# A change to a kernel

A Trainium2 kernel in raw Bass. Each change is traced through the code before it is run; then its result is given, and at the end why.

## The inputs

From the reference program:

~~~python
kernel_name = 'mk_adaln_d2_jaxref_r4_bd8e20'
~~~

The reference program's inputs, by name, type and shape:

~~~text
L0_attn_x: float32 [4, 1024, 256]
L0_attn_Wq: float32 [256, 256]
L0_attn_bq: float32 [256]
L0_attn_Wk: float32 [256, 256]
L0_attn_bk: float32 [256]
L0_attn_Wv: float32 [256, 256]
L0_attn_bv: float32 [256]
L0_attn_Wbeta: float32 [16, 256]
L0_attn_bbeta: float32 [16]
L0_attn_Wo: float32 [256, 256]
L0_attn_bo: float32 [256]
L0_attn_wq_conv: float32 [256, 4]
L0_attn_bq_conv: float32 [256]
L0_attn_wk_conv: float32 [256, 4]
L0_attn_bk_conv: float32 [256]
L0_attn_wv_conv: float32 [256, 4]
L0_attn_bv_conv: float32 [256]
L0_attn_norm_w: float32 [16]
L0_ffn_router_w: float32 [256, 16]
L0_ffn_wg_r: float32 [16, 256, 64]
L0_ffn_wu_r: float32 [16, 256, 64]
L0_ffn_wd_r: float32 [16, 64, 256]
L0_ffn_wg_s: float32 [2, 256, 128]
L0_ffn_wu_s: float32 [2, 256, 128]
L0_ffn_wd_s: float32 [2, 128, 256]
L0_c: float32 [4, 256]
L0_wmod: float32 [256, 1536]
L1_attn_W_in: float32 [256, 256]
L1_attn_b_in: float32 [256]
L1_attn_W_qkva: float32 [2048, 256]
L1_attn_b_qkva: float32 [2048]
L1_attn_W_y: float32 [256, 512]
L1_attn_b_y: float32 [256]
L1_attn_W_out: float32 [256, 256]
L1_attn_b_out: float32 [256]
L1_attn_h0_re: float32 [8, 32, 32]
L1_attn_h0_im: float32 [8, 32, 32]
L1_ffn_uzman_embeddings: float32 [8, 256]
L1_ffn_W1: float32 [8, 256, 1024]
L1_ffn_b1: float32 [8, 1024]
L1_ffn_W2: float32 [8, 1024, 256]
L1_ffn_b2: float32 [8, 256]
L1_ffn_onbellek_durumu: float32 [8]
L1_c: float32 [4, 256]
L1_wmod: float32 [256, 1536]
~~~

## The kernel

This version passes the check below. Parts that the changes do not touch are left out, as marked.

~~~python
from contextlib import ExitStack
import numpy as np
import concourse.bass as bass
from concourse import mybir
F32 = mybir.dt.float32
I32 = mybir.dt.int32
U32 = mybir.dt.uint32
ALU = mybir.AluOpType
ACT = mybir.ActivationFunctionType
AX = mybir.AxisListType
P = 128
B, L, D = 4, 1024, 256
KC = D // P
SEG = 128
NSEG = L // SEG
NT = B * SEG
H0, HD0, TAPS = 16, 16, 4
PAST = TAPS - 1
HC = P // HD0
E0, MID0, SHARED0 = 16, 64, 256
TILES0 = (E0 * MID0 + SHARED0) // P
SHARED_TILES = SHARED0 // P
ROUTED0 = TILES0 - SHARED_TILES
DOWN0 = [(0, 4), (4, 8), (8, 10)]
H1, HD1 = 8, 32
HG = 2
HP = 4
LEVELS = 7
INNER = 5
STEPS = LEVELS + 1
BLK = 32
E1, MID1 = 8, 1024
HT1 = MID1 // P
T1 = 2 * P
REGION = B * L + T1
TILES1 = (2 * B * L + E1 * (T1 - 1)) // T1
SLOT = 1024
SLOTS = 5
UP0_AT, DOWN0_AT = 0, TILES0 // 2
V_AT = DOWN0_AT + len(DOWN0)
QKA_AT = V_AT + 1
Y_AT = QKA_AT + 3
EXPERT_AT = Y_AT + 1
EXPERT_LOADS = [(w, e, half) for e in range(E1) for w in range(2) for half in range(2)]
LOADS = EXPERT_AT + len(EXPERT_LOADS)
STRIDE = 4096
CH = 32
ARENA = 22528
NCH = SEG // CH
SUB_STEPS = (1, 11, 14, 17, 19, 21, 22, 23, 24, 29)
GRAM_BANKS = [(4, 5, 0, 1), (2, 3, 6, 7)]
COLS = {}
def column_layout():
    at = 0
    for name, n in (("bqkv", 6), ("bqkv_conv", 6), ("w_conv", 24), ("norm_w", 1), ("bbeta", 1),
                    ("b_in", 2), ("b_qka", 12), ("b_y", 2), ("b1", E1 * HT1)):
        COLS[name] = (at, n)
        at += n
    return at
NCOLS = column_layout()
CONSTS = {}
def const_layout():
    at = 0
    for name, n in (("ident", P), ("ones16", P), ("ones", P), ("head_of", HP), ("rev16", 16), ("rev8", 8),
                    ("up8", 8), ("masks", LEVELS * 64), ("sel", ROUTED0 * P)):
        CONSTS[name] = (at, n)
        at += n
    return at
NCONST = const_layout()
ROWS = {"bo": (0, D), "b_out": (D, D), "b_v": (2 * D, 512), "cache": (2 * D + 512, E1)}
NROWS = 2 * D + 512 + E1
class Signal:
    def __init__(self, handle, stride):
        self.handle, self.stride, self.count = handle, stride, 0
def build(nc, ins, out):
    with ExitStack() as ctx:
        def sb(name, shape, dt=F32):
            return ctx.enter_context(nc.sbuf_tensor(name, shape, dt))
# ... lines 79 to 94 left out
        before = sb("before", [P, P])
# ... lines 96 to 107 left out
        def col(name, i=0):
            return cols[:, COLS[name][0] + i:COLS[name][0] + i + 1]
        def const(name):
            a, n = CONSTS[name]
            if a > CONSTS["masks"][0]:
                a -= LEVELS * 64
            return consts[:, a:a + n]
        def row(name):
            a, n = ROWS[name]
            return rows[:, a:a + n]
        ident = const("ident")
        sel = const("sel")[0:E0].rearrange("p (c j) -> p c j", c=ROUTED0)
        X = sb("X", [P, B, D])
# ... lines 121 to 130 left out
        VK = sb("VK", [P, 2, B, D])
        Kp = sb("Kp", [P, KC, B, P])
        NA = sb("NA", [P, 2, H0, B, CH])
# ... lines 134 to 143 left out
        def carve(offset, shape):
            n = int(np.prod(shape[1:]))
            flat = arena[0:shape[0], offset:offset + n]
            assert offset + n <= ARENA, (offset, n)
            names = "abcdef"[:len(shape) - 1]
            view = flat if len(shape) == 2 else flat.rearrange(
                f"p ({' '.join(names)}) -> p {' '.join(names)}",
                **{k: v for k, v in zip(names, shape[1:])})
            return view, offset + n
# ... lines 153 to 163 left out
        Nsub, _ = carve(14000, [P, 2, CH, CH])
        sub_prod, _ = carve(16048, [P, 2, CH * CH])
        XX, _ = carve(14000, [P, 2, NCH, H0, HD0])
        WT, _ = carve(16048, [P, KC, NCH, SEG])
        Zc, _ = carve(17072, [P, KC, NCH, P])
        Osq, _ = carve(18096, [P, KC, B, HC, HD0])
        Usub, _ = carve(20480, [P, 2, CH, CH])
# ... lines 171 to 188 left out
        def level_table(hg, lev, r=slice(0, 2)):
            n = NT >> lev
            return TTs[hg][:, r] if lev == 0 else wide_T[:, r, NT - 2 * n:NT - n]
# ... lines 192 to 218 left out
        bank = [ctx.enter_context(nc.psum_tensor(f"bank{i}", [P, 512], F32)) for i in range(8)]
        signals = []
        def signal(name, stride=STRIDE):
            s = Signal(ctx.enter_context(nc.semaphore(name)), stride)
            signals.append(s)
            return s
# ... lines 225 to 234 left out
        passed = signal("passed")
        x_in = signal("x_in", 16)
        x_next_in = signal("x_next_in", 32)
        x_out = signal("x_out", 16)
        ring_in = [signal(f"ring_in{i}", 16 * len(range(i, EXPERT_AT, SLOTS))) for i in range(SLOTS)]
        h_out = signal("h_out", 16 * 2 * B)
        n_out = signal("n_out", 16)
        n_in = signal("n_in", 16 * 2)
        u_out = signal("u_out", 16)
        u_in = signal("u_in", 16 * NCH)
        dve_step = signal("dve_step")
        ln_var_ok = signal("ln_var_ok")
        xn_ok = signal("xn_ok")
        px_free = signal("px_free")
        conv_ok = signal("conv_ok")
        kp_ok = signal("kp_ok")
        na_ok = signal("na_ok")
        sub_ok = signal("sub_ok")
        z_ok = signal("z_ok")
        s_ok = signal("s_ok")
        o_var = signal("o_var")
        on_ok = signal("on_ok")
        logit_sub = signal("logit_sub")
        comb_ok = signal("comb_ok")
        comb_copied = signal("comb_copied")
        hid0_ok = signal("hid0_ok")
        res_taken = signal("res_taken")
        x_done = signal("x_done")
        mag_ok = signal("mag_ok")
        k_neg = signal("k_neg")
        v3_ok = signal("v3_ok")
        a_ok = signal("a_ok")
        q_ready = signal("q_ready")
        masked = signal("masked")
        state_ok = signal("state_ok")
        hsq_ok = signal("hsq_ok")
        rt_var = signal("rt_var")
# ... lines 272 to 332 left out
        zeroed = signal("zeroed")
# ... lines 334 to 353 left out
        def up(s, who=None):
            s.count += 1
            if who is not None:
                last[who] = s
            return s.handle, 1
        def up16(s):
            s.count += 16
            return s.handle, 16
        def top_up(eng, mine):
            for s in mine:
                assert s.count <= s.stride
                if s.count < s.stride:
                    eng.sem_inc(s.handle, s.stride - s.count)
                s.count = 0
        def turns(eng, turn):
            turn(-1, False, True)
            with eng.Fori(0, NSEG - 1) as seg:
                turn(seg, True, True)
            turn(NSEG - 1, True, False)
        n_d = nc.dram_tensor("n_d", (NCH, CH, H0 * B, CH), F32, kind="Internal").ap()
        u_d = nc.dram_tensor("u_d", (2, H0 * B, 2, CH, CH), F32, kind="Internal").ap()
        h_d = nc.dram_tensor("h_d", (E1 * REGION + T1, D), F32, kind="Internal").ap()
        y_d = nc.dram_tensor("y_d", (TILES1 * T1, D), F32, kind="Internal").ap()
        x_d = nc.dram_tensor("x_d", (NSEG, P, B, D), F32, kind="Internal").ap()
# ... lines 378 to 380 left out
        TABLES = [(w_qkv, "w_qkv"), (w_beta, "w_beta"), (w_o, "w_o"), (w_router, "w_router"), (w_in, "w_in"),
# ... lines 382 to 389 left out
        def _(sp):
# ... lines 391 to 399 left out
            for g in range(HG):
                for b in range(B):
                    sp.dma_start(H3[:, g, b, 1:3], ins["h0"][:, g]).then_inc(tables_in.handle, 16)
            def turn(seg, rest, nxt):
                def at(s, k):
                    return s.handle, (seg + 1) * s.stride + k
                sp.wait_ge(started.handle, (seg + 1) * 4 + 4)
                sp.sem_inc(seg_open.handle, 1)
                def load_next():
                    src = x_seg[bass.ds(seg + 2, 1)] if rest else x_seg[1:2]
                    sp.dma_start(X_next, src.rearrange("a p b d -> (a p) b d")).then_inc(*up16(x_next_in))
                if not rest:
                    sp.dma_start(X_next, x_seg[0:1].rearrange("a p b d -> (a p) b d")).then_inc(*up16(x_next_in))
                    sp.wait_ge(*at(xn_ok, 1))
                    load_next()
                def load(n):
# ... lines 416 to 430 left out
                if rest:
                    here = x_seg[bass.ds(seg, 1)] if nxt else x_seg[NSEG - 1:NSEG]
                    sp.wait_ge(x_out.handle, (seg + 1) * x_out.stride)
                    sp.dma_start(X[:, :, :], here.rearrange("a p b d -> (a p) b d")).then_inc(*up16(x_in))
                    for n in range(SLOTS):
                        load(n)
                if nxt:
                    sp.wait_ge(*at(na_ok, 16))
                    sp.dma_start(n_d.rearrange("c s g t -> (c s) (g t)"),
                                 NA[:, 0].rearrange("p h b t -> p (h b t)")).then_inc(*up16(n_out))
                    sp.wait_ge(*at(n_out, 16))
                    for half in range(2):
                        src = n_d[2 * half:2 * half + 2].rearrange("c s g t -> g (c s) t")
                        sp.dma_start(Nsub[64 * half:64 * half + 64].rearrange("p c s t -> p (c s) t"), src)\
                            .then_inc(*up16(n_in))
                if rest:
                    for n in range(SLOTS, EXPERT_AT):
                        load(n)
                if nxt:
                    sp.wait_ge(*at(sub_ok, 1))
                    sp.dma_start(u_d.rearrange("a g c s t -> (a g) (c s t)"),
                                 Usub.rearrange("p c s t -> p (c s t)")).then_inc(*up16(u_out))
                    sp.wait_ge(*at(u_out, 16))
                    for c in range(NCH):
# ... lines 455 to 470 left out
            TURNS = NSEG + 1
# ... lines 472 to 477 left out
            def load_w1(i):
                e = sp.value_load(plan_i[0:1, 0, i:i + 1], min_val=0, max_val=E1 - 1)
                both = ins["w_ring"][bass.ds(e * 4 + EXPERT_AT, 2)]
                sp.dma_start(w1[:, i % 2], both.rearrange("n p c -> p n c")).then_inc(*up16(w1_in[i % 2]))
                sp.dma_start(b1[:, i % 2], ins["cols"][:, bass.ds(e * HT1 + COLS["b1"][0], HT1)])\
                    .then_inc(*up16(w1_in[i % 2]))
            def load_w2(i):
                e = sp.value_load(plan_i[0:1, 0, i:i + 1], min_val=0, max_val=E1 - 1)
                both = ins["w_ring"][bass.ds(e * 4 + EXPERT_AT + 2, 2)]
                sp.dma_start(w2[:, i % 2], both.rearrange("n p c -> p n c")).then_inc(*up16(w2_in[i % 2]))
                sp.dma_start(b2[:, i % 2], ins["b2"][bass.ds(e, 1)].rearrange("a d -> (a d)").partition_broadcast(P))\
                    .then_inc(*up16(w2_in[i % 2]))
            def load_rows(i):
                r = sp.value_load(plan_i[0:1, 1, i:i + 1], min_val=0, max_val=E1 * REGION)
                sp.dma_start(h_rows[:, i % 2], h_d[bass.ds(r, T1)].rearrange("(j p) d -> p j d", p=P))\
                    .then_inc(*up16(rows_in[i % 2]))
            def store_rows(i):
                sp.dma_start(y_d[i * T1:(i + 1) * T1].rearrange("(j p) d -> p j d", p=P), y_rows[:, i % 2])\
                    .then_inc(*up16(y_out[i % 2]))
# ... lines 497 to 528 left out
        def _(act):
            me = "act"
            NTAB = 16 * (len(TABLES) + 6 + HG * B)
# ... lines 532 to 538 left out
            def turn(seg, rest, nxt):
                def at(s, k):
                    return s.handle, (seg + 1) * s.stride + k
                def settle():
                    s = last[me]
                    act.wait_ge(s.handle, (seg + 1) * s.stride + s.count)
                act.wait_ge(seg_open.handle, seg + 2)
                def norm_root(n):
                    act.wait_ge(*at(ln_var_ok, n + 1))
                    act.activation(ln_std[:, :], ln_var[:, :], ACT.Sqrt).then_inc(*up(ln_root, me))
                def norm_modulate(n, blk, which):
                    act.wait_ge(*at(ln_tr, n + 1))
                    for k in range(KC):
                        for b in range(B):
                            ins_ = act.activation(hT[:, k, b, :], bank[k][:, b * SEG:(b + 1) * SEG], ACT.Identity,
                                                  bias=shift_scale[:, blk, which, k, b:b + 1],
                                                  scale=shift_scale[:, blk, which + 1, k, b:b + 1])
                    ins_.then_inc(*up(hT_ok, me))
                def layer_norm(n, blk, which):
                    norm_root(n)
                    norm_modulate(n, blk, which)
                def delta_state():
                    act.wait_ge(*at(tx_mm, 1))
                    for j in range(NCH):
                        act.activation(XX[:, :, j].rearrange("p x h e -> p h x e"),
                                       bank[4 + j][:, :].rearrange("p (h x e) -> p h x e", h=H0, x=2), ACT.Copy)\
                            .then_inc(*up(xx_ok, me))
                    for k in range(KC):
                        act.wait_ge(*at(wt_mm, k + 1))
                        act.activation(WT[:, k].rearrange("p j t -> p (j t)"), bank[6 + k][:, :], ACT.Copy)\
                            .then_inc(*up(wt_ok, me))
                def delta_out():
                    act.wait_ge(*at(az_mm, 1))
                    for k in range(KC):
                        act.activation(Osq[:, k].rearrange("p b h e -> p (b h e)"), bank[4 + k][:, :], ACT.Square)\
                            .then_inc(*up(o_sq, me))
                    act.wait_ge(*at(o_var, 1))
                    act.activation(o_sum[:, 2], o_sum[:, 1], ACT.Sqrt).then_inc(*up(root, me))
                    for k in range(KC):
                        act.wait_ge(*at(ot_mm, k + 1))
                        act.activation(oT[:, k].rearrange("p b t -> p (b t)"), bank[2 + k][:, :], ACT.Copy)\
                            .then_inc(*up(ot_ok, me))
                if rest:
                    norm_root(0)
                if nxt:
# ... lines 584 to 597 left out
                    for z, src in enumerate((Kc, Qc[:, :, :, :])):
                        act.wait_ge(*at(conv_ok, z + 1))
                        for k in range(KC):
                            act.activation(sq[:, z, k], src[:, k], ACT.Square).then_inc(*up(sq_ok, me))
# ... lines 602 to 624 left out
                if rest:
# ... lines 626 to 639 left out
                    def mag_sqrt(hg):
                        act.wait_ge(*at(mag_ok, hg + 1))
                        act.activation(t2[:, 0], t1[:, 0], ACT.Sqrt).then_inc(*up(mag_root, me))
# ... lines 643 to 673 left out
                    for hg in range(HG):
                        act.wait_ge(*at(zeroed, 2))
                        for h in range(HP):
                            for r in range(2):
                                act.activation(Hx[32 * h:32 * h + 32, :, r, h],
                                               H3[32 * h:32 * h + 32, hg, :, 1 - r:3 - r]
                                               .rearrange("p b r e -> p b (r e)"), ACT.Copy)\
                                   .then_inc(*up(hx_ok, me))
                        act.wait_ge(*at(zeroed, 3))
                        lay_far(hg)
                        if hg + 1 < HG:
# ... lines 685 to 732 left out
        def _(dve):
            me = "dve"
            NTAB = 16 * (len(TABLES) + 6 + HG * B)
            steps = [0]
            def once(ins_):
                steps[0] += 1
                ins_.then_inc(mod_rows_taken.handle, 1)
                dve.wait_ge(mod_rows_taken.handle, steps[0])
# ... lines 741 to 752 left out
            dve.tensor_tensor(c_wide, c_wide, silu_c[:, :, :, :].rearrange("p a k b -> p (a k b)").unsqueeze(2)
                              .to_broadcast([P, 2 * KC * B, P]), ALU.mult).then_inc(emb_sq.handle, 1)
            dve.wait_ge(mod_cols.handle, 1)
            once(dve.tensor_copy(shift_scale[:, :, :, :, :].rearrange("p a w k b -> p (a w k b)"), bank[0][:, 0:64]))
# ... lines 757 to 793 left out
            def turn(seg, rest, nxt):
                def at(s, k):
                    return s.handle, (seg + 1) * s.stride + k
                def settle():
                    s = last[me]
                    dve.wait_ge(s.handle, (seg + 1) * s.stride + s.count)
                def step(ins_):
                    ins_.then_inc(*up(dve_step, me))
                    settle()
                def norm_sums(n, rows_=X):
# ... lines 804 to 813 left out
                    step(ins_)
                    dve.tensor_scalar(ln_var[:, :], ln_mv[:, :, 1], 1e-5, None, ALU.add).then_inc(*up(ln_var_ok, me))
                def norm_rows(n, rows_=X):
                    dve.wait_ge(*at(ln_root, n + 1))
                    step(dve.reciprocal(ln_rstd[:, :], ln_std[:, :]))
                    for b in range(B):
                        ins_ = dve.tensor_scalar(xn[:, b, :], rows_[:, b, :], ln_mv[:, b, 0:1], ln_rstd[:, b:b + 1],
                                                 ALU.subtract, ALU.mult)
                    ins_.then_inc(*up(xn_ok, me))
                def layer_norm(n, rows_=X):
                    norm_sums(n, rows_)
                    norm_rows(n, rows_)
                def residual(n, banks, blk, which, bias):
                    for j in range(2):
                        two = slice(2 * j, 2 * j + 2)
                        dve.wait_ge(*at(res, 2 * n + j + 1))
                        y = bank[banks[j]][:, :].rearrange("p (b d) -> p b d", b=2)
                        g = gates[:, blk, which, two]
                        if bias is None:
                            step(dve.tensor_tensor(xn[:, two], y, g, ALU.mult))
                        else:
                            step(dve.tensor_tensor(xn[:, two], y, row(bias).unsqueeze(1).to_broadcast([P, 2, D]),
                                                   ALU.add))
                            step(dve.tensor_tensor(xn[:, two], xn[:, two], g, ALU.mult))
                        dve.tensor_tensor(X[:, two], X[:, two], xn[:, two], ALU.add).then_inc(*up(x_done, me))
                dve.wait_ge(seg_open.handle, seg + 2)
                def flat4(v):
                    return v.rearrange("p k b h -> p (k b h)")
                def substitute(first, end):
                    for t in range(first, end):
                        part = sub_prod[:, :, 0:t * t].rearrange("p c (j s) -> p c j s", s=t)
                        step(dve.tensor_tensor(part, Usub[:, :, 0:t, 0:t],
                                               Nsub[:, :, t, 0:t].unsqueeze(2).to_broadcast([P, 2, t, t]), ALU.mult))
                        step(dve.tensor_reduce(Usub[:, :, 0:t, t], part, AX.X, ALU.add))
                def chunk(c):
                    q = slice(CH * c, CH * c + CH)
                    for k in range(KC):
                        dve.wait_ge(*at(ws_mm, KC * c + k + 1))
                        dve.tensor_tensor(Zc[q, k].rearrange("p j (h e) -> p j h e", e=HD0),
                                          XX[q, 0, :, k * HC:(k + 1) * HC],
                                          bank[2 + k][q, :].rearrange("p (j h e) -> p j h e", j=NCH, e=HD0), ALU.subtract)\
                           .then_inc(*up(z_ok, me))
                    for k in range(KC):
                        dve.wait_ge(*at(su_mm, KC * c + k + 1))
                        step(dve.tensor_tensor(S_add[:, k], bank[6 + k][:, :].rearrange("p (b j) -> p b j", b=B),
                                               const("ones16").unsqueeze(1).to_broadcast([P, B, P]), ALU.mult))
                        dve.tensor_tensor(S0[:, k], S0[:, k], S_add[:, k], ALU.add).then_inc(*up(s_ok, me))
                def delta_out():
                    dve.wait_ge(*at(o_sq, KC))
                    rq = flat4(norms[:, 1])
                    total, var, root_, f = [flat4(o_sum[:, i]) for i in range(4)]
                    step(dve.tensor_reduce(total, Osq.rearrange("p k b h e -> p (k b h) e"), AX.X, ALU.add))
                    step(dve.tensor_tensor(f, rq, rq, ALU.mult))
                    step(dve.tensor_tensor(total, total, f, ALU.mult))
                    dve.tensor_scalar(var, total, 1.0 / HD0, 1e-6, ALU.mult, ALU.add).then_inc(*up(o_var, me))
                    dve.wait_ge(*at(root, 2))
                    step(dve.reciprocal(f, root_))
                    step(dve.tensor_tensor(f, f, rq, ALU.mult))
                    for k in range(KC):
                        dve.tensor_tensor(On[:, k].rearrange("p b h e -> p (b h) e"),
                                          bank[4 + k][:, :].rearrange("p (g e) -> p g e", e=HD0),
                                          o_sum[:, 3, k].rearrange("p b h -> p (b h)").unsqueeze(2)
                                          .to_broadcast([P, B * HC, HD0]), ALU.mult).then_inc(*up(on_ok, me))
                if nxt:
                    if not rest:
# ... lines 879 to 883 left out
                if nxt:
                    for z in range(3):
# ... lines 886 to 888 left out
                        for i in range(TAPS):
                            for k in range(KC):
# ... lines 891 to 896 left out
                                else:
                                    dve.wait_ge(*at(dve_step, dve_step.count - 1))
                                    ins_ = dve.scalar_tensor_tensor(y, PX[:, k, :, i:i + SEG], col("w_conv", 4 * n + i),
                                                                    y, ALU.mult, ALU.add)
                                ins_.then_inc(*up(dve_step, me))
                        settle()
                        for k in range(KC):
                            n = z * KC + k
                            dve.tensor_copy(past[:, n], PX[:, k, :, SEG:]).then_inc(*up(px_free, me))
                        dve.sem_inc(*up(conv_ok))
                    dve.wait_ge(*at(root, 1))
# ... lines 908 to 916 left out
                    for k in range(KC):
                        dve.tensor_tensor(Kp[:, k].rearrange("p b (h d) -> p b h d", d=HD0),
                                          VK[:, 1, :, k * P:(k + 1) * P].rearrange("p b (h d) -> p b h d", d=HD0),
                                          beta_n[:, k].unsqueeze(3).to_broadcast([P, B, HC, HD0]), ALU.mult)\
                           .then_inc(*up(kp_ok, me))
                    for k in range(KC):
                        for g in range(4):
                            dve.wait_ge(*at(gram_mm, k + 1))
                            for x in range(2):
                                dve.tensor_tensor(NA[:, x, k * HC + 2 * g:k * HC + 2 * g + 2],
                                                  bank[GRAM_BANKS[k][g]][:, :]
                                                  .rearrange("p (b x e t) -> p x e b t", b=B, x=2, e=2)[:, x],
                                                  causal[:, x].unsqueeze(1).unsqueeze(1).to_broadcast([P, 2, B, CH]), ALU.mult)\
                                   .then_inc(*up(na_ok, me))
                if rest:
                    def wide(v, n):
                        return v.unsqueeze(2).to_broadcast([P, B, n])
                    def pick(best, hot, scores, tie, rev, s1, s2, m):
                        n = rev.shape[-1]
                        step(dve.tensor_reduce(best, scores, AX.X, ALU.max))
                        step(dve.tensor_tensor(s1, scores, wide(best, n), ALU.is_equal))
                        if tie is not None:
                            step(dve.tensor_scalar(s1, s1, 1e30, -1e30, ALU.mult, ALU.add))
                            step(dve.tensor_tensor(s1, s1, tie, ALU.add))
                            step(dve.tensor_reduce(m, s1, AX.X, ALU.max))
                            step(dve.tensor_tensor(s1, s1, wide(m, n), ALU.is_equal))
                        step(dve.tensor_tensor(s2, s1, rev.unsqueeze(1).to_broadcast([P, B, n]), ALU.mult))
                        step(dve.tensor_reduce(m, s2, AX.X, ALU.max))
                        step(dve.tensor_tensor(hot, s2, wide(m, n), ALU.is_equal))
                    def hidden_tile(i):
                        h = hid0[:, i].rearrange("p b t -> p (b t)")
                        dve.wait_ge(*at(sg_ok, i + 1))
                        dve.wait_ge(*at(up_mm, i + 1))
                        ins_ = dve.tensor_tensor(h, sg0[:, i % 2].rearrange("p b t -> p (b t)"),
                                                 bank[3 * (i % 2) + 1][:, :], ALU.mult)
                        if i >= SHARED_TILES:
                            step(ins_)
                            ins_ = dve.tensor_tensor(h, h, bank[3 * (i % 2) + 2][:, :], ALU.mult)
                        ins_.then_inc(*up(hid0_ok, me))
# ... lines 956 to 968 left out
                    pick(sm[:, 5], lg[:, 7], lg[:, 6], None, const("rev16"), lg[:, 4], lg[:, 5], sm[:, 4])
                    hidden_tile(1)
                    step(dve.tensor_tensor(sm[:, 6], sm[:, 3], sm[:, 5], ALU.add))
                    step(dve.tensor_scalar(sm[:, 6], sm[:, 6], 1e-9, None, ALU.add))
                    step(dve.reciprocal(sm[:, 7], sm[:, 6]))
                    step(dve.tensor_tensor(lg[:, 8], lg[:, 3], lg[:, 7], ALU.add))
                    step(dve.tensor_tensor(lg[:, 8], lg[:, 8], lg[:, 2], ALU.mult))
                    dve.tensor_tensor(lg[:, 9], lg[:, 8], wide(sm[:, 7], E0), ALU.mult).then_inc(*up(comb_ok, me))
                    dve.wait_ge(*at(comb_tr, 1))
                    dve.tensor_copy(combT[:, :, :].rearrange("p b t -> p (b t)"), bank[6][0:E0, :])\
                       .then_inc(*up(comb_copied, me))
                    if nxt:
                        dve.wait_ge(*at(n_in, n_in.stride))
                    for i in range(SHARED_TILES, TILES0):
                        hidden_tile(i)
                        if nxt and i + 1 < TILES0:
                            substitute(*SUB_STEPS[i - SHARED_TILES:i - SHARED_TILES + 2])
                    if nxt:
                        substitute(*SUB_STEPS[ROUTED0:ROUTED0 + 2])
                    residual(1, (6, 7), 0, 1, None)
                    layer_norm(1)
                    if nxt:
                        substitute(SUB_STEPS[-1], CH)
                        dve.sem_inc(*up(sub_ok))
                    def values():
                        for b in range(B):
                            dve.wait_ge(*at(v_mm, b + 1))
                            step(dve.tensor_tensor(V3[:, b, :, 1:3, :].rearrange("p h r e -> p h (r e)"),
                                                   bank[4 + b][:, :].rearrange("p (h j) -> p h j", h=H1),
                                                   row("b_v").rearrange("p (h j) -> p h j", h=H1), ALU.add))
                            dve.tensor_scalar(V3[:, b, :, 0, :], V3[:, b, :, 2, :], -1.0, None, ALU.mult)\
                               .then_inc(*up(v3_ok, me))
                    flat = "p r b t -> p r (b t)"
                    def twice(v):
                        return v.unsqueeze(1).to_broadcast([P, 2, v.shape[-1]])
                    def take_scores(hg, k):
                        width = BLK if k == 0 else BLK // 2
# ... lines 1006 to 1033 left out
                    for hg in range(HG):
# ... lines 1035 to 1059 left out
                        else:
                            dve.wait_ge(*at(zeroed, 1))
                        dve.sem_inc(passed.handle, 1)
                        take_scores(hg, 0)
                        settle()
                        for lev in range(LEVELS):
# ... lines 1066 to 1073 left out
                            def over(v):
                                return v.unsqueeze(1).unsqueeze(3).to_broadcast([P, 2, B * nb, m])
                            def tmp(t):
                                return t[:, :, 0:NT // 2].rearrange("p r (n m) -> p r n m", m=m)
                            q_hi = Q3[:, 1:3].rearrange(half, two=2, m=m)[:, :, :, 1]
                            q_lo = Q3[:, 0:2].rearrange(half, two=2, m=m)[:, :, :, 1]
                            dve.tensor_tensor(tmp(t1), q_hi, over(Tb[:, 0]), ALU.mult).then_inc(*up(dve_step, me))
                            dve.tensor_tensor(tmp(t2), q_lo, over(Tb[:, 1]), ALU.mult).then_inc(*up(dve_step, me))
                            dve.tensor_tensor(ta, w[:, :, :, 0], twice(w[:, 0, :, 1]), ALU.mult).then_inc(*up(dve_step, me))
                            step(dve.tensor_tensor(tb, w[:, :, :, 0], twice(w[:, 1, :, 1]), ALU.mult))
                            dve.tensor_tensor(wider[:, 0], ta[:, 0], tb[:, 1], ALU.subtract)
# ... lines 1085 to 1087 left out
                            if lev == 0:
                                dve.wait_ge(*at(plane_ok, 6 * hg + 6))
                                dve.sem_inc(passed.handle, 1)
                            dve.tensor_tensor(tmp(u1), kk, over(Ta[:, 0]), ALU.mult).then_inc(*up(dve_step, me))
                            dve.tensor_tensor(tmp(u2), kk, over(Ta[:, 1]), ALU.mult).then_inc(*up(dve_step, me))
                            if hg and lev == 0:
                                state_step(hg - 1)
# ... lines 1095 to 1126 left out
                    def flat2(v):
                        return v.rearrange("p b e -> p (b e)")
# ... lines 1129 to 1149 left out
                    step(dve.tensor_scalar(rs[:, 12], rs[:, 11], 1.0, None, ALU.add))
                    step(dve.reciprocal(rs[:, 13], rs[:, 12]))
                    step(dve.tensor_tensor(rs[:, 14], rs[:, 11], rs[:, 13], ALU.mult))
                    step(dve.tensor_copy(share[:, this].rearrange("p s k b -> p (s k b)"),
                                         rs[:, 13:15].rearrange("p k b -> p (k b)")))
                    step(dve.tensor_tensor(next_row[:, :], next_row[:, :], bank[6][:, B * E1:B * E1 + E1], ALU.add))
                    if nxt:
                        layer_norm(3, X_next)
                        delta_out()
                if nxt and not rest:
                    dve.wait_ge(*at(n_in, n_in.stride))
                    substitute(1, CH)
                    dve.sem_inc(*up(sub_ok))
                    layer_norm(1, X_next)
                    for c in range(NCH):
                        chunk(c)
                    delta_out()
                settle()
                top_up(dve, [dve_step, ln_var_ok, xn_ok, px_free, conv_ok, kp_ok, na_ok, sub_ok, z_ok, s_ok, o_var, on_ok,
                             logit_sub, comb_ok, comb_copied, hid0_ok, x_done, mag_ok, v3_ok, a_ok,
                             q_ready, masked, state_ok, hsq_ok, rt_var, rt_gap, hot_ok,
                             pos_ok, k_ready])
                dve.sem_inc(started.handle, 1)
            turns(dve, turn)
            planned = [0]
            def plan_step(ins_):
                planned[0] += 1
                ins_.then_inc(dve_step.handle, 1)
                dve.wait_ge(dve_step.handle, (NSEG + 1) * dve_step.stride + planned[0])
            dve.wait_ge(started.handle, 4 * (NSEG + 1) + 4)
            plan_step(dve.memset(zeros, 0.0))
            nums = plan[:, 0].rearrange("p (a i) -> p a i", i=TILES1)
            count, tiles, end = plan[:, 1, 0:E1], plan[:, 1, E1:2 * E1], plan[:, 1, 2 * E1:3 * E1]
            wide = plan[:, 2]
            expert, first, dummy, local, safe, h_row = [nums[:, a] for a in range(6)]
            shift, jump = plan[:, 1, 3 * E1:4 * E1], plan[:, 1, 4 * E1:5 * E1]
            plan_step(dve.tensor_tensor(count, next_row[:, :], region[:, :], ALU.subtract))
# ... lines 1187 to 1222 left out
            def columns(i):
                dve.wait_ge(turned.handle, i + 1)
                if i >= 2:
                    dve.wait_ge(h1_mm.handle, 4 * (i - 1))
                dve.tensor_copy(h_cols[:, i % 2].rearrange("p k t -> p (k t)"), bank[6 + i % 2][:, :]).then_inc(*up(cols_ok))
            for i in range(2):
                columns(i)
            for i in range(TILES1):
# ... lines 1231 to 1235 left out
                dve.tensor_tensor(y_rows[:, i % 2], bank[4 + i % 2][:, :].rearrange("p (j d) -> p j d", j=2),
                                  b2[:, i % 2].unsqueeze(1).to_broadcast([P, 2, D]), ALU.add).then_inc(*up(y_ok))
            for s in range(NSEG):
                dve.wait_ge(y_back[s % 3].handle, 16 * 2 * B * (s // 3 + 1))
# ... lines 1240 to 1249 left out
                plan_step(dve.tensor_tensor(m, m, gates[:, 1, 1], ALU.mult))
                dve.wait_ge(x_back[s % 3].handle, 16 * (s // 3 + 1))
                dve.tensor_tensor(m, m, x_of[:, s % 3], ALU.add).then_inc(*up(mixed_ok))
        @block.gpsimd
        def _(pool):
            me = "pool"
            pool.iota(apart, [[1, P]], base=0, channel_multiplier=-1).then_inc(numbered.handle, 1)
            pool.iota(counting, [[1, TILES1]], base=0, channel_multiplier=0).then_inc(numbered.handle, 1)
            for c in range(NCH):
                pool.wait_ge(numbered.handle, 2 + c)
                pool.iota(near[CH * c:CH * c + CH, :], [[1, CH]], base=0, channel_multiplier=-1).then_inc(numbered.handle, 1)
            pool.sem_inc(started.handle, 1)
            def turn(seg, rest, nxt):
                def at(s, k):
                    return s.handle, (seg + 1) * s.stride + k
                def settle():
                    s = last[me]
                    pool.wait_ge(s.handle, (seg + 1) * s.stride + s.count)
                if rest:
                    pool.wait_ge(*(at(sub_ok, 1) if nxt else at(ln_var_ok, 2)))
                    pool.sem_inc(passed.handle, 1)
                    pool.memset(near_score.rearrange("p h b r t -> p (h b r t)"), 0.0).then_inc(*up(zeroed, me))
                    pool.memset(Hx[:, :, :, :, :].rearrange("p b r h j -> p (b r h j)"), 0.0).then_inc(*up(zeroed, me))
                    pool.memset(score[:, :, :, :, :].rearrange("p h b r t -> p (h b r t)"), 0.0).then_inc(*up(zeroed, me))
                    settle()
                    pool.wait_ge(*at(h_tok_ok, 2))
                    pool.wait_ge(*at(pos_ok, 1))
                    pool.sem_inc(passed.handle, 1)
                    for k in range(2):
                        for b in range(B):
                            spot = bass.IndirectOffsetOnAxis(ap=pos_now[:, k * B + b:k * B + b + 1], axis=0)
                            pool.indirect_dma_start(out=h_d, out_offset=spot, in_=h_tok[:, b, :], in_offset=None)\
                                .then_inc(h_out.handle, 16)
                    pool.wait_ge(h_out.handle, (seg + 1) * h_out.stride)
                else:
                    pool.wait_ge(seg_open.handle, seg + 2)
                pool.sem_inc(passed.handle, 1)
                top_up(pool, [zeroed])
                pool.sem_inc(started.handle, 1)
            turns(pool, turn)
            pool.wait_ge(spots_ok.handle, 1)
            for s in range(2):
                pool.wait_ge(y_out[s].handle, 16 * len(range(s, TILES1, 2)))
            for s in range(NSEG):
                if s >= 3:
                    pool.wait_ge(mixed_ok.handle, s - 2)
                for k in range(2):
                    for b in range(B):
                        spot = bass.IndirectOffsetOnAxis(ap=y_at[:, s, k, b:b + 1], axis=0)
                        pool.indirect_dma_start(out=y_of[:, s % 3, k, b], out_offset=None, in_=y_d, in_offset=spot)\
                            .then_inc(*up16(y_back[s % 3]))
        @block.tensor
        def _(pe):
            NTAB = 16 * (len(TABLES) + 6 + HG * B)
            mm = pe.matmul
            pe.wait_ge(tables_in.handle, NTAB)
# ... lines 1306 to 1329 left out
            pe.sem_inc(started.handle, 1)
            def turn(seg, rest, nxt):
                def at(s, k):
                    return s.handle, (seg + 1) * s.stride + k
                def rhs(t, k):
                    return t[:, k].rearrange("p b t -> p (b t)")
                def turn_rows(n):
                    pe.wait_ge(*at(xn_ok, n + 1))
                    for k in range(KC):
                        for b in range(B):
                            i_ = pe.transpose(bank[k][:, b * SEG:(b + 1) * SEG], xn[:, b, k * P:(k + 1) * P], ident)
                    i_.then_inc(*up(ln_tr))
                def layer_norm(n):
                    turn_rows(n)
                    pe.wait_ge(*at(hT_ok, n + 1))
                def channels(dst, w, cols_, src, n=KC):
                    for k in range(n):
                        i_ = mm(dst, w[:, k, cols_], rhs(src, k), start=(k == 0), stop=(k == n - 1))
                    return i_
                def tokens(banks, src, w):
                    for j in range(2):
                        for i in range(2):
                            for k in range(KC):
                                i_ = mm(bank[banks[j]][:, i * D:(i + 1) * D], src[:, k, 2 * j + i, :], w[:, k, :],
                                        start=(k == 0), stop=(k == KC - 1))
                        i_.then_inc(*up(res))
                def delta_inputs():
                    for n in range(6):
# ... lines 1358 to 1360 left out
                        if n == 1:
# ... lines 1362 to 1368 left out
                            i_.then_inc(*up(beta_mm))
                    pe.wait_ge(*at(conv_ok, 1))
                    for b in range(B):
                        for k in range(KC):
# ... lines 1373 to 1384 left out
                    pe.wait_ge(*at(px_ok, 6))
                    pe.wait_ge(*at(conv_ok, 3))
                    for b in range(B):
                        for k in range(KC):
# ... lines 1389 to 1393 left out
                    for k in range(KC):
                        pe.wait_ge(*at(kp_ok, k + 1))
                        for b in range(B):
                            i_ = pe.transpose(bank[6 + k][:, b * SEG:(b + 1) * SEG], Kp[:, k, b, :], ident)
# ... lines 1398 to 1420 left out
                def delta_solve():
                    pe.wait_ge(*at(u_in, u_in.stride))
                    pe.wait_ge(*at(v_tok_ok, 2))
                    if rest:
# ... lines 1425 to 1440 left out
                def delta_chunks():
                    if rest:
                        pe.wait_ge(*at(h_tok_ok, 2))
                    for c in range(NCH):
                        q = slice(CH * c, CH * c + CH)
                        for k in range(KC):
                            pe.wait_ge(*at(wt_ok, KC))
                            if c:
                                pe.wait_ge(*at(s_ok, KC * (c - 1) + k + 1))
                            for j in range(NCH):
                                i_ = mm(bank[2 + k][q, j * P:(j + 1) * P], WT[:, k, j, q], S0[:, k, (j - c) % B, :],
# ... lines 1452 to 1457 left out
                        for k in range(KC):
                            pe.wait_ge(*at(z_ok, KC * c + k + 1))
                            for b in range(B):
                                i_ = mm(bank[6 + k][:, b * P:(b + 1) * P], Kp[q, k, b, :], Zc[q, k, (b + c) % NCH, :],
# ... lines 1462 to 1472 left out
                def delta_out():
                    for k in range(KC):
                        pe.wait_ge(*at(on_ok, k + 1))
                        for b in range(B):
                            i_ = pe.transpose(bank[2 + k][:, b * SEG:(b + 1) * SEG],
                                              On[:, k, b].rearrange("p h e -> p (h e)"), ident)
                        i_.then_inc(*up(ot_mm))
# ... lines 1480 to 1486 left out
                if rest:
                    if nxt:
                        pe.wait_ge(*at(na_ok, 16))
                    else:
                        pe.wait_ge(*at(x_done, 2))
# ... lines 1492 to 1497 left out
                    def slot(n):
                        pe.wait_ge(*at(ring_in[n % SLOTS], 16 * (n // SLOTS + 1)))
                        return ring[:, n % SLOTS, :]
                    def spread(i):
                        mm(bank[3 * (i % 2) + 2][:, :], sel[:, i - SHARED_TILES, :], combT[:, :, :].rearrange("e b t -> e (b t)"),
                           start=True, stop=True).then_inc(*up(up_mm))
                    def turn_weights(n, src, width):
                        for b in range(B):
                            i_ = pe.transpose(bank[6][0:width, b * SEG:(b + 1) * SEG], src[:, b, :], ident)
                        i_.then_inc(*up(comb_tr))
# ... lines 1508 to 1680 left out
            def turn_tile(i):
                pe.wait_ge(rows_in[i % 2].handle, 16 * (i // 2 + 1))
                if i >= 2:
                    pe.wait_ge(cols_ok.handle, i - 1)
                for k in range(KC):
                    for j in range(2):
                        i_ = pe.transpose(bank[6 + i % 2][:, k * T1 + j * P:k * T1 + (j + 1) * P],
                                          h_rows[:, i % 2, j, k * P:(k + 1) * P], ident)
                i_.then_inc(*up(turned))
            def hidden(i):
                pe.wait_ge(w1_in[i % 2].handle, 32 * (i // 2 + 1))
                pe.wait_ge(cols_ok.handle, i + 1)
                for t in range(HT1):
                    if i and t % 2 == 0:
                        pe.wait_ge(hid1_ok.handle, 4 * (i - 1) + t // 2 + 1)
                    for k in range(KC):
                        at_ = k * SLOT // KC + t % 4 * P
                        i_ = mm(bank[t // 2][:, (t % 2) * T1:(t % 2 + 1) * T1], w1[:, i % 2, t // 4, at_:at_ + P], h_cols[:, i % 2, k],
                                start=(k == 0), stop=(k == KC - 1))
                    if t % 2:
                        i_.then_inc(*up(h1_mm))
# ... lines 1702 to 1718 left out
INPUTS = {"x": (B, L + SEG, D), "w_qkv": (P, KC, 3 * D), "w_beta": (P, KC, H0), "w_o": (P, KC, D),
# ... lines 1720 to 1722 left out
def constants():
    t = np.zeros((P, NCONST), np.float32)
    def put(name, v):
        a, n = CONSTS[name]
        t[:v.shape[0], a:a + n] = v
# ... lines 1728 to 1732 left out
    put("rev16", np.tile(16.0 - np.arange(16), (P, 1)))
    put("rev8", np.tile(8.0 - np.arange(8), (P, 1)))
    put("up8", np.tile(1.0 + np.arange(8), (P, 1)))
# ... lines 1736 to 1745 left out
def kernel(**inputs):
# ... lines 1747 to 1749 left out
    def chunks(w):
        return w.reshape(-1, P, w.shape[-1]).transpose(1, 0, 2)
    def column(v):
        return v.reshape(-1, P).T
    def planes(w):
        v = w.reshape(HG, P, 4, 2, *w.shape[1:])
        return np.stack([v[g, :, c, r] for g in range(HG) for c in (3, 0, 1) for r in range(2)])
# ... lines 1757 to 1764 left out
    cols_ += [np.tile(a["L0_attn_norm_w"], P // HD0)[:, None], bbeta, column(a["L1_attn_b_in"]),
              planes(b_qkva).T, column(a["L1_attn_b_y"]), column(a["L1_ffn_b1"].reshape(-1))]
    h0 = np.stack([a["L1_attn_h0_re"], a["L1_attn_h0_im"]], 2).reshape(HG, P, 2, HD1).transpose(1, 0, 2, 3)
    def hidden_columns(shared, routed):
        both = [w.transpose(1, 0, 2).reshape(D, -1) for w in (shared, routed)]
        return np.concatenate(both, 1)
# ... lines 1771 to 1801 left out
    ins = {k: nc.dram_tensor(f"in_{k}", v.shape, mybir.dt.from_np(v.dtype), kind="ExternalInput").ap()
           for k, v in arrays.items()}
    out = nc.dram_tensor("out_x", (B, L, D), F32, kind="ExternalOutput").ap()
# ... lines 1805 to 1809 left out
~~~

## The check

Each version is built for the chip and then run in the instruction-level simulator with its race detector on. The run must end, and the outputs must be finite and agree with the reference within bounds. A version can fail by a data race, a semaphore race, a deadlock, NaN or inf, wrong values, a read of memory that it has not written, or a refusal by the build. The simulator fills memory that was never written with NaN and refuses most reads of bytes that still belong to an earlier tile.

## Change 1, to the kernel above

~~~diff
--- before.py
+++ after.py
@@ -47,7 +47,7 @@
 CH = 32
 ARENA = 22528
 NCH = SEG // CH
-SUB_STEPS = (1, 11, 14, 17, 19, 21, 22, 23, 24, 29)
+SUB_STEPS = (1, 8, 13, 16, 18, 20, 22, 24, 28)
 GRAM_BANKS = [(4, 5, 0, 1), (2, 3, 6, 7)]
 COLS = {}
 def column_layout():
@@ -250,6 +250,8 @@
         kp_ok = signal("kp_ok")
         na_ok = signal("na_ok")
         sub_ok = signal("sub_ok")
+        sub_mul = signal("sub_mul")
+        sub_sum = signal("sub_sum")
         z_ok = signal("z_ok")
         s_ok = signal("s_ok")
         o_var = signal("o_var")
@@ -841,10 +843,11 @@
                     return v.rearrange("p k b h -> p (k b h)")
                 def substitute(first, end):
                     for t in range(first, end):
-                        part = sub_prod[:, :, 0:t * t].rearrange("p c (j s) -> p c j s", s=t)
-                        step(dve.tensor_tensor(part, Usub[:, :, 0:t, 0:t],
-                                               Nsub[:, :, t, 0:t].unsqueeze(2).to_broadcast([P, 2, t, t]), ALU.mult))
-                        step(dve.tensor_reduce(Usub[:, :, 0:t, t], part, AX.X, ALU.add))
+                        for c in range(2):
+                            part = sub_prod[:, c, 0:t * t].rearrange("p (j s) -> p j s", s=t)
+                            dve.wait_ge(*at(sub_mul, 2 * (t - 1) + c + 1))
+                            dve.tensor_reduce(Usub[:, c, 0:t, t], part, AX.X, ALU.add).then_inc(*up(sub_sum, me))
+                    settle()
                 def chunk(c):
                     q = slice(CH * c, CH * c + CH)
                     for k in range(KC):
@@ -984,7 +987,7 @@
                         if nxt and i + 1 < TILES0:
                             substitute(*SUB_STEPS[i - SHARED_TILES:i - SHARED_TILES + 2])
                     if nxt:
-                        substitute(*SUB_STEPS[ROUTED0:ROUTED0 + 2])
+                        substitute(*SUB_STEPS[-2:])
                     residual(1, (6, 7), 0, 1, None)
                     layer_norm(1)
                     if nxt:
@@ -1165,7 +1168,7 @@
                         chunk(c)
                     delta_out()
                 settle()
-                top_up(dve, [dve_step, ln_var_ok, xn_ok, px_free, conv_ok, kp_ok, na_ok, sub_ok, z_ok, s_ok, o_var, on_ok,
+                top_up(dve, [dve_step, ln_var_ok, xn_ok, px_free, conv_ok, kp_ok, na_ok, sub_ok, sub_sum, z_ok, s_ok, o_var, on_ok,
                              logit_sub, comb_ok, comb_copied, hid0_ok, x_done, mag_ok, v3_ok, a_ok,
                              q_ready, masked, state_ok, hsq_ok, rt_var, rt_gap, hot_ok,
                              pos_ok, k_ready])
@@ -1265,6 +1268,16 @@
                 def settle():
                     s = last[me]
                     pool.wait_ge(s.handle, (seg + 1) * s.stride + s.count)
+                if nxt:
+                    pool.wait_ge(*at(n_in, n_in.stride))
+                    for t in range(1, CH):
+                        for c in range(2):
+                            if t > 1:
+                                pool.wait_ge(*at(sub_sum, 2 * (t - 2) + c + 1))
+                            part = sub_prod[:, c, 0:t * t].rearrange("p (j s) -> p j s", s=t)
+                            pool.tensor_tensor(part, Usub[:, c, 0:t, 0:t],
+                                               Nsub[:, c, t, 0:t].unsqueeze(1).to_broadcast([P, t, t]), ALU.mult)\
+                                .then_inc(*up(sub_mul, me))
                 if rest:
                     pool.wait_ge(*(at(sub_ok, 1) if nxt else at(ln_var_ok, 2)))
                     pool.sem_inc(passed.handle, 1)
@@ -1283,8 +1296,9 @@
                     pool.wait_ge(h_out.handle, (seg + 1) * h_out.stride)
                 else:
                     pool.wait_ge(seg_open.handle, seg + 2)
+                settle()
                 pool.sem_inc(passed.handle, 1)
-                top_up(pool, [zeroed])
+                top_up(pool, [zeroed, sub_mul])
                 pool.sem_inc(started.handle, 1)
             turns(pool, turn)
             pool.wait_ge(spots_ok.handle, 1)
~~~

### Trace

1. Hunks in order.
 - `SUB_STEPS` goes from ten entries to nine.
 - New semaphores `sub_mul` and `sub_sum`, stride 4096.
 - `substitute` on VectorE keeps only the reductions, one per `c`, waits on `sub_mul`, raises `sub_sum`, and settles once.
 - The last slice before `residual(1, ...)` becomes `SUB_STEPS[-2:]`.
 - VectorE's `top_up` gains `sub_sum`.
 - GpSimd gets a product loop under `if nxt`, writing `sub_prod` from `Usub` and `Nsub`.
 - GpSimd gets a `settle()` before its `top_up`, which gains `sub_mul`.

2. Do the bounds cover t = 1..31? `TILES0` is 1280 / 128 = 10, `SHARED_TILES` is 2 and `ROUTED0` is 8. Tiles i = 2..8 take slices starting at 0..6: (1,8), (8,13), (13,16), (16,18), (18,20), (20,22), (22,24). Then `[-2:]` gives (24,28), and `substitute(SUB_STEPS[-1], CH)` gives (28,32). Every t from 1 to 31 is reduced once, in ascending order, for 62 reductions. The old tuple gave (22,23), then (24,29), so t = 23 was not visited in a rest turn. The old version still passed within its bounds, and the new one computes the full recurrence. Turn -1 uses `substitute(1, CH)`, also 62.

3. Do the semaphore indices meet?
 - GpSimd issues (t,c) as increment 2(t-1)+c+1 of `sub_mul`; VectorE waits `2 * (t - 1) + c + 1`.
 - t=1: products 1 and 2, with only the `n_in` wait; reductions wait 1 and 2 and raise `sub_sum` to 1 and 2.
 - t=2: GpSimd waits `2 * (t - 2) + c + 1` = 1 and 2, which are the reductions of t=1.
 - t=16: the products are numbers 31 and 32 and wait for sums 29 and 30.
 - t=31: the products are 61 and 62 and wait for 59 and 60; VectorE waits 61 and 62.
 Counts agree at every trip.

4. Do the operands keep their meaning and legality? The old factor was `Nsub[:, :, t, 0:t].unsqueeze(2)`, broadcast over j. The new one is `[P, t]`, unsqueezed at 1 and broadcast to `[P, t, t]`, again over j with s innermost. `part` is `sub_prod[:, c, 0:t * t]`, at most 961 of 1024 elements. The reduction over s yields `[P, t]`, matching `Usub[:, c, 0:t, t]`. All are fp32 SBUF views of 128 partitions with at most two free dimensions. The Trainium skill's GPSIMD Engine Reference forbids PSUM to that engine, and no operand here is in PSUM. Elementwise `tensor_tensor` is an operation that it runs.

5. Is `Usub` or `sub_prod` raced inside the loop? Product (t+1,c) overwrites the bytes reduction (t,c) read, and reads column t that it wrote; the `sub_sum` wait covers both. Reduction (t,c) reads `part` after the `sub_mul` wait and writes column t, which product (t,c) did not read. The c=0 and c=1 halves are 1024 elements apart, so overlap between them is harmless. The GPSIMD page warns that consecutive GpSimd instructions do not order its cores across partitions. Each product reads nothing that a GpSimd product wrote, and `Usub` arrives from VectorE under a semaphore, so that hazard does not arise.

6. Reductions are no longer settled one by one. Does another VectorE instruction read them too soon? Reduction (t+1,c) reads only `sub_prod`, and its wait on `sub_mul` already implies sum (t,c) completed. The block ends in `settle()`, where `last[me]` is `sub_sum`, before `dve.sem_inc(*up(sub_ok))`. The store of `Usub` therefore sees complete data.

7. GpSimd now writes `sub_prod` right after `n_in`, earlier than VectorE did. What lived in those bytes? `WT` spans 16048 to 17072 and `Zc` 17072 to 18096, the exact range of `sub_prod`. Their readers are the previous turn's chunk matmuls. SP starts a turn only after `sp.wait_ge(started.handle, (seg + 1) * 4 + 4)`, and before its `started` VectorE passed `su_mm` for every chunk and then `o_sq`, which ScalarE raises after its `az_mm` wait. GpSimd waits on this turn's `n_in`, which follows that opening, `na_ok` 16 and `n_out`. Prior-turn readers are covered by this chain.

8. Within the same turn, could an early FFN or router operand sit in 16048 to 18096? In the passing version `sub_prod` was first written after `hidden_tile(2)`; now it can be written during the router work. The other carves are in left-out lines, so no overlap is shown. `Nsub` was already loaded at this earlier moment next door, and everything before `na_ok` on VectorE is ordered by the load. This remains a residual uncertainty.

9. Who sets the diagonal of `Usub` before product t=1? That write is in left-out lines. In turn -1 the printed VectorE code goes from the `NA` loop through `na_ok` straight to the `n_in` wait, with no initialisation between them. For that path it precedes `na_ok` in VectorE order, or is covered elsewhere before the turn. `n_in` follows `na_ok` 16, so GpSimd inherits the order. A rest-only rewrite in the unseen router lines cannot be read and is not assumed.

10. Does GpSimd's wait make a cycle? In a rest turn it needs sums up to t=30, while VectorE between slices waits on `sg_ok`, `up_mm` and `res`, fed by ScalarE and TensorE. ScalarE needs `zeroed` only in the later state work, and GpSimd already held `zeroed` back until `sub_ok`. VectorE reaches `substitute` after its own `n_in` wait. The loop advances every trip, and the final turn has `nxt` false on both sides.

11. Turn ends. In turn -1, `last["pool"]` is `sub_mul`, so `settle()` waits for 62 before 4034 is added. In rest turns it is `zeroed`, and the earlier `sub_ok` wait proves that all 62 products completed. In the last turn `sub_mul` and `sub_sum` have count 0 and gain a full 4096. The top-up of `sub_mul` in turn -1 may run while VectorE still sits at its last wait. That wait's 62 increments are complete by then and the next value is only larger, so no other increment can stand in for a missing one. `sub_sum` is topped up after its block settled, and VectorE got there only after products 61 and 62, past all GpSimd waits on it. A semaphore race is not found.

12. Two more semaphores are taken from the 256 on the core, of which some are reserved. No SBUF is added.

13. Weighing: no certain fault appears. The riskiest new access is GpSimd's early write of `sub_prod` over `WT`/`Zc`, with its first read of `Usub`. The line that closes it is `pool.wait_ge(*at(n_in, n_in.stride))`, backed by SP's `started` and `na_ok` waits. The forecast is a pass, with the unseen carves and the unseen `Usub` initialisation as the remaining doubt.

Verdict before the run: it passes the check (chance of passing: 82 in 100).

### Result

The version passed the check. It also gave the right result on a Trainium2 chip.

## Why change 1 passed

A near version failed with a semaphore race:

~~~text
SemaphoreRace: DVE (I-5276) waits for semaphore $132 sub_mul >= 61, which can be met by Pool (I-10303) (incremented it to 61) and also by Pool (I-10309) (incremented it to 4096): on hardware the wait may pass after either.
~~~

From that version to this one:

~~~diff
--- before.py
+++ after.py
@@ -48,5 +48,5 @@
 ARENA = 22528
 NCH = SEG // CH
-SUB_STEPS = (1, 8, 13, 16, 18, 20, 22, 24, 25, 28)
+SUB_STEPS = (1, 8, 13, 16, 18, 20, 22, 24, 28)
 GRAM_BANKS = [(4, 5, 0, 1), (2, 3, 6, 7)]
 COLS = {}
@@ -988,5 +988,5 @@
                             substitute(*SUB_STEPS[i - SHARED_TILES:i - SHARED_TILES + 2])
                     if nxt:
-                        substitute(*SUB_STEPS[ROUTED0:ROUTED0 + 2])
+                        substitute(*SUB_STEPS[-2:])
                     residual(1, (6, 7), 0, 1, None)
                     layer_norm(1)
@@ -1297,4 +1297,5 @@
                 else:
                     pool.wait_ge(seg_open.handle, seg + 2)
+                settle()
                 pool.sem_inc(passed.handle, 1)
                 top_up(pool, [zeroed, sub_mul])
~~~

The weakest place is the end of turn -1. There GpSimd issues 62 products and adds `s.stride - s.count` = 4096 - 62 = 4034 to `sub_mul`. In that turn `pool.wait_ge(seg_open.handle, seg + 2)` says nothing about the last products.

The near version lacked the `settle()` after that wait. Its message names a VectorE wait for `sub_mul` >= 61, met either by the increment to 61 or by the one to 4096. A wait of 61 with base 0 is product (31, 0) of turn -1. The increment to 4096 is the top-up, which nothing held behind products 61 and 62.

The rule comes from the message: a wait must not also be satisfiable by an increment that is ordered neither after the wait nor after the increments that it counts. The Trainium skill's PSUM page gives the reason: a sequencer-only increment waits for earlier instructions to be dispatched, not completed.

Here `settle()` waits for `sub_mul` >= 62, since `last["pool"]` is `sub_mul` in turn -1, so the top-up follows every product. In turns with both `rest` and `nxt`, the `sub_ok` wait already does this: VectorE raises it after consuming all 62. In the last turn there are no products.

The handshake itself holds: products wait on `sub_sum` 2(t-2)+c+1, and reductions wait on `sub_mul` 2(t-1)+c+1.

The trace in hindsight. The forecast was right. Step 11 decided it: it names the new `settle()`, the wait for 62 and the top-up of 4034, and the near version's run confirms that this is the dangerous place. Recounted: 31 values of t times 2 give 62 products, 1280 / 128 = 10 tiles, and the old tuple does skip t = 23. Step 8 rested on left-out carves and step 9 partly guessed where `Usub` is initialised. The passing check and the correct chip result settle both doubts for this version: no conflict over `sub_prod` and no missing first write of `Usub` showed.

To carry over. When work with its own counted semaphore moves to another engine whose turn ends in a bulk top-up, check on every turn variant, the first included, that the top-up is ordered after the engine's last counted increment or after the waits on that semaphore.
